# A change to a kernel

A Trainium2 kernel in Tile. Each change is traced through the code before it is run; then its result is given, and at the end why.

## The inputs

The reference program's inputs, by name, type and shape:

~~~text
L0_attn_x: float32 [4, 1024, 256]
L0_attn_w_qkv: float32 [768, 256]
L0_attn_w_proj: float32 [256, 256]
L0_attn_b_proj: float32 [256]
L0_attn_q_gamma: float32 [16]
L0_attn_q_beta: float32 [16]
L0_attn_k_gamma: float32 [16]
L0_attn_k_beta: float32 [16]
L0_ffn_w_gate: int32 [768, 256]
L0_ffn_w_up: int32 [768, 256]
L0_ffn_w_down: int32 [256, 768]
L1_attn_w_qkv: float32 [256, 768]
L1_attn_w_out: float32 [256, 256]
L1_attn_head_scales: float32 [8]
L1_ffn_norm_weight: float32 [256]
L1_ffn_router_weight: float32 [16, 256]
L1_ffn_router_bias: float32 [16]
L1_ffn_fc1_weight: float32 [12, 1024, 256]
L1_ffn_fc1_bias: float32 [12, 1024]
L1_ffn_fc2_weight: float32 [12, 256, 1024]
L1_ffn_fc2_bias: float32 [12, 256]
L1_ffn_constant_vectors: float32 [2, 256]
~~~

## The kernel

This version passes the check below. Parts that the changes do not touch are left out, as marked.

~~~python
from contextlib import ExitStack
import numpy as np
import concourse.bass as bass
import concourse.tile as tile
from concourse import mybir
from concourse._compat import with_exitstack
from concourse.masks import make_identity
F32 = mybir.dt.float32
BF16 = mybir.dt.bfloat16
I32 = mybir.dt.int32
AF = mybir.ActivationFunctionType
ALU = mybir.AluOpType
AX = mybir.AxisListType
PSUM = bass.MemoryType.PSUM
DRAM = bass.MemoryType.DRAM
P = 128
B, S, C = 4, 1024, 256
N = B * S
NT = N // P
TB = S // P
# ... lines 21 to 23 left out
FF1, E, EM, CAP = 1024, 16, 12, 512
ECH = CAP // P
NSLOT = EM * CAP
ROW = C + 4
NEG = -1.0e30
@with_exitstack
def postln_layers_kernel(ctx: ExitStack, tc: tile.TileContext, a: dict, out: bass.AP):
    nc = tc.nc
    const = ctx.enter_context(tc.tile_pool(name="const", bufs=1))
    dram = ctx.enter_context(tc.tile_pool(name="dram", bufs=1, space=DRAM))
    ident = const.tile([P, P], F32, name="ident")
    make_identity(nc, ident)
    mask_h = const.tile([P, P], BF16, name="mask_h")
    nc.gpsimd.memset(mask_h, 0.0)
    nc.gpsimd.affine_select(
        out=mask_h, in_=mask_h, pattern=[[-1, P]], compare_op=ALU.is_ge, fill=NEG, base=0, channel_multiplier=1
    )
    neg_half = const.tile([P, 1], F32, name="neg_half")
    nc.gpsimd.memset(neg_half, -0.5)
    ident_h = const.tile([P, P], BF16, name="ident_h")
    nc.vector.tensor_copy(ident_h, ident)
    ones_h = const.tile([P, P], BF16, name="ones_h")
    nc.gpsimd.memset(ones_h, 1.0)
    disp_d = dram.tile([NSLOT + 2 * N, ROW], F32, name="disp_d")
    acc_d = dram.tile([N + CAP, C], F32, name="acc_d")
    acc_rows = acc_d[0:N, :].rearrange("(p t) d -> p t d", t=NT)
    before = const.tile([P, P], F32, name="before")
    nc.gpsimd.memset(before, 1.0)
    nc.gpsimd.affine_select(
        out=before, in_=before, pattern=[[1, P]], compare_op=ALU.is_gt, fill=0.0, base=0, channel_multiplier=-1
    )
    ones = const.tile([P, P], F32, name="ones")
    nc.gpsimd.memset(ones, 1.0)
    eidx_i = const.tile([P, E], I32, name="eidx_i")
    nc.gpsimd.iota(eidx_i, pattern=[[1, E]], base=-E, channel_multiplier=0)
    eidx = const.tile([P, E], F32, name="eidx")
# ... lines 60 to 67 stand in the diff
    def transpose_to(dst, src, pool, name):
        n = dst.shape[1]
        pt = pool.tile([P, 512], F32, tag="m", name=name)
        for i in range(n):
            nc.tensor.transpose(pt[:, i * P : (i + 1) * P], src(i), ident)
        nc.any.tensor_copy(dst, pt[:, : n * P].rearrange("p (n q) -> p n q", n=n))
    def inv_std(work, var, n, name, rs=None):
        if rs is None:
            rs = work.tile([P, n], F32, tag="rstd", bufs=4, name=f"rs_{name}")
        nc.gpsimd.tensor_scalar(rs, var, 1e-5, None, ALU.add)
        nc.gpsimd.tensor_tensor(rs, rs, neg_half.to_broadcast([P, n]), ALU.pow)
        return rs
    def normalise(x, mean, rs):
        nc.vector.tensor_scalar(x, x, mean, rs, ALU.subtract, ALU.mult)
    with ExitStack() as main:
        ps_s = main.enter_context(tc.tile_pool(name="ps_s", bufs=6, space=PSUM))
        ps_av = main.enter_context(tc.tile_pool(name="ps_av", bufs=1, space=PSUM))
        ps_m = main.enter_context(tc.tile_pool(name="ps_m", bufs=1, space=PSUM))
        wp = main.enter_context(tc.tile_pool(name="wp", bufs=1))
        act = main.enter_context(tc.tile_pool(name="act", bufs=1))
        only_first = ExitStack()
        fa = only_first.enter_context(tc.tile_pool(name="fa", bufs=1, side="right"))
# ... lines 90 to 93 left out
        def later(n, fn):
            due.append((now_at[0] + n, fn))
        def tick():
            now_at[0] += 1
            run = [f for at, f in due if at <= now_at[0]]
            due[:] = [d for d in due if d[0] > now_at[0]]
            for f in run:
                f()
        def flush():
            while due:
                tick()
        def bank(name, big):
            if big:
                return ps_s.tile([P, 512], F32, tag="s", name=name)
            return ps_m.tile([P, 512], F32, tag="m", name=name)
        def load_xin(b, j, name):
            t = fa.tile([P, 2, 256], F32, tag="xin", bufs=2, name=f"xin{name}_{b}_{j}")
            lo = b * S + j * 256
            nc.sync.dma_start(t, a["xT"][:, lo : lo + 256].rearrange("(c p) n -> p c n", p=P))
            return t
        w0 = fa.tile([P, 2, 3 * C], F32, name="w0")
# ... lines 115 to 132 left out
        gc, gs, bt = [], [], []
# ... lines 134 to 163 left out
        def project_qk(b, pr, first=False):
            def piece(j, big):
# ... lines 166 to 168 left out
                        fa.tile([P, TB, 2, 8], F32, tag="ss", bufs=1, name=f"ss_{b}_{pr}"),
# ... lines 170 to 185 left out
                def squares():
                    sq = fa.tile([P, 512], F32, tag="sq", bufs=1, name=f"sq0_{b}_{pr}_{j}")
                    nc.gpsimd.tensor_tensor(sq, x, x, ALU.mult)
                    def sums():
# ... lines 190 to 196 left out
                if first:
                    squares()()
                    if j == 3:
                        flat = ss.rearrange("p t s h -> p (t s h)")
# ... lines 201 to 203 left out
                else:
                    def start():
                        sums = squares()
# ... lines 207 to 211 left out
        def project_v(b):
            def piece(j, big):
                xin = load_xin(b, j, "v")
                ps = bank(f"v0_{b}_{j}", big)
                for i in range(2):
                    for c in range(2):
                        nc.tensor.matmul(
                            ps[:, i * 256 : (i + 1) * 256],
                            xin[:, c, i * P : (i + 1) * P],
                            w0[:, c, 512:768],
                            start=c == 0,
                            stop=c == 1,
                        )
                nc.scalar.copy(va0[:, 2 * j : 2 * j + 2, :, 0:D0], ps.rearrange("p (t h d) -> p t h d", t=2, h=H0))
# ... lines 226 to 232 left out
        def stash_qk(b, pr):
            kept = {}
            def piece(j, big):
                if j == 0:
                    kept["x"] = act.tile([P, TB * 256], F32, tag="va1", bufs=1, name=f"xs_{b}_{pr}")
                    kept["ss"] = act.tile([P, TB * 16], F32, tag="k1", bufs=G1, name=f"sss_{b}_{pr}")
                xin = load_xin(b, j, f"k{pr}")
                ps = bank(f"qk0_{b}_{pr}_{j}", big)
                for i in range(2):
                    for c in range(2):
                        nc.tensor.matmul(
                            ps[:, i * 256 : (i + 1) * 256],
                            xin[:, c, i * P : (i + 1) * P],
                            w0[:, c, pr * 256 : (pr + 1) * 256],
                            start=c == 0,
                            stop=c == 1,
                        )
                x = kept["x"][:, j * 512 : (j + 1) * 512]
                nc.scalar.copy(x, ps)
                def squares():
                    sq = act.tile([P, 512], F32, tag="q1", bufs=G1, name=f"sqs_{b}_{pr}_{j}")
                    nc.gpsimd.tensor_tensor(sq, x, x, ALU.mult)
                    ss = kept["ss"][:, j * 32 : (j + 1) * 32]
                    later(1, lambda: nc.vector.tensor_reduce(ss, sq.rearrange("p (h d) -> p h d", d=D0), AX.X, ALU.add))
                def store():
                    nc.sync.dma_start(qk_d[b, pr], kept["x"])
                    nc.sync.dma_start(ss_d[b, pr], kept["ss"])
                later(1, squares)
                if j == 3:
                    later(3, store)
            return [lambda big, j=j: piece(j, big) for j in range(4)]
        def stash_v(b):
            def piece(j, big):
                xin = load_xin(b, j, "v")
                ps = bank(f"v0_{b}_{j}", big)
                for i in range(2):
                    for c in range(2):
                        nc.tensor.matmul(
                            ps[:, i * 256 : (i + 1) * 256],
                            xin[:, c, i * P : (i + 1) * P],
                            w0[:, c, 512:768],
                            start=c == 0,
                            stop=c == 1,
                        )
                x = act.tile([P, 512], F32, tag="nmT", bufs=2, name=f"vs_{b}_{j}")
                nc.scalar.copy(x, ps)
                later(1, lambda: nc.sync.dma_start(v_d[b][:, j * 512 : (j + 1) * 512], x))
            return [lambda big, j=j: piece(j, big) for j in range(4)]
        def load_heads(b, pr):
            xr = fa.tile([P, TB, 2, 8, D0], F32, tag="xr", bufs=1, name=f"xr_{b}_{pr}")
            ss = fa.tile([P, TB, 2, 8], F32, tag="ss", bufs=1, name=f"ss_{b}_{pr}")
            heads[b, pr] = (xr, ss)
            flat = ss.rearrange("p t s h -> p (t s h)")
# ... lines 286 to 294 left out
        def load_v(b):
            def piece(j):
                x = fa.tile([P, 2, 256], F32, tag="xin", bufs=2, name=f"vl_{b}_{j}")
                nc.sync.dma_start(x.rearrange("p c n -> p (c n)"), v_d[b][:, j * 512 : (j + 1) * 512])
                nc.scalar.copy(
                    va0[:, 2 * j : 2 * j + 2, :, 0:D0], x.rearrange("p t (h d) -> p t h d", h=H0)
                )
            return [lambda big, j=j: piece(j) for j in range(4)]
        class Maxima:
            def __init__(self, b, g, engines):
# ... lines 305 to 330 left out
                def steps():
# ... lines 332 to 342 left out
            def turn(self, s, u, big=False, name=""):
                pt = bank(f"pt{s}_{self.b}_{self.g}_{u}{name}", big)
# ... lines 345 to 365 left out
        class Attend:
# ... lines 367 to 382 left out
            def values(self, i):
# ... lines 384 to 386 left out
                for h in range(4):
                    nc.tensor.matmul(
# ... lines 389 to 392 left out
                        stop=kt == TB - 1,
                    )
                if kt == TB - 1:
                    self.avs[qb] = act.tile([P, 512], F32, tag="avs", bufs=2, name=f"avs0_{self.b}_{self.g}_{qb}")
                    nc.scalar.copy(self.avs[qb], self.av)
            def unload(self, qb, big=False):
                pt = bank(f"pto_{self.b}_{self.g}_{qb}", big)
                for t in range(4):
                    nc.tensor.transpose(pt[:, t * P : (t + 1) * P], self.avs[qb][:, t * P : (t + 1) * P], ident)
                p4 = pt.rearrange("p (t h d) -> p t h d", t=4, h=4)
                rc = act.tile([P, 4, 4], F32, tag="rc", bufs=2, name=f"rc_{self.b}_{self.g}_{qb}")
                nc.vector.reciprocal(rc, p4[:, :, :, D0])
                nc.vector.tensor_tensor(
                    self.oq[:, 4 * qb : 4 * qb + 4, 64 * self.g : 64 * self.g + 64].rearrange(
                        "p t (h d) -> p t h d", h=4
                    ),
                    p4[:, :, :, 0:D0],
                    rc.unsqueeze(3).to_broadcast([P, 4, 4, D0]),
                    ALU.mult,
                )
        xs = {}
        def load_x(b, t):
            x = act.tile([P, C], F32, tag="x", bufs=2 * TB, name=f"x_{b}_{t}")
# ... lines 416 to 422 stand in the diff
            x, mv = xs[b, t], mvs[b]
            nc.vector.tensor_tensor(x, ps, x, ALU.add)
            st = act.tile([P, 6], F32, tag="bnst", bufs=4, name=f"st_{name}_{b}_{t}")
            nc.vector.bn_stats(st, x)
            nc.vector.bn_aggr(mv[:, t % 2], st)
            if t % 2:
# ... lines 429 to 434 stand in the diff
                        open_rows.discard(key)
                    later(1, rows)
                open_rows.add(key)
                later(1, root)
        def out_project(b, oqs, w, name):
            oTs = {}
            def turn(h, c, big):
                if c == 0:
                    oTs[h] = act.tile([P, 2, 512], F32, tag="hT", bufs=1, name=f"oT{name}_{b}_{h}")
                pt = bank(f"pt{name}_{b}_{h}_{c}", big)
                for i in range(4):
                    nc.tensor.transpose(
                        pt[:, i * P : (i + 1) * P], oqs[b][:, 4 * h + i, c * P : (c + 1) * P], ident
                    )
                nc.scalar.copy(oTs[h][:, c, :], pt)
            def project(j, big):
                ps = bank(f"pp{name}_{b}_{j}", big)
                for i in range(2):
                    q = slice((2 * j + i) % 4 * P, ((2 * j + i) % 4 + 1) * P)
                    for c in range(2):
                        nc.tensor.matmul(
                            ps[:, i * 256 : (i + 1) * 256], oTs[j // 2][:, c, q], w[:, c, :], start=c == 0, stop=c == 1
                        )
                for i in range(2):
                    add_residual(b, 2 * j + i, ps[:, i * 256 : (i + 1) * 256], name)
            out = []
            for h in range(2):
                out += [lambda big, h=h, c=c: turn(h, c, big) for c in range(2)]
                out += [lambda big, j=j: project(j, big) for j in (2 * h, 2 * h + 1)]
            return out
        def turn_x(b, j, name, big):
            assert (b, j) not in open_rows
            d = act.tile([P, 2, 256], F32, tag="xT", bufs=2, name=f"xT{name}_{b}_{j}")
            pt = bank(f"ptx{name}_{b}_{j}", big)
            for c in range(2):
                for i in range(2):
                    o = (2 * c + i) * P
                    nc.tensor.transpose(pt[:, o : o + P], xs[b, 2 * j + i][:, c * P : (c + 1) * P], ident)
            nc.scalar.copy(d.rearrange("p c n -> p (c n)"), pt)
            return d
        def ffn0(b):
            xT, hT = {}, {}
            def turn(j, big):
                xT[j] = turn_x(b, j, "f", big)
            def gate_up(j, f, big):
# ... lines 480 to 482 left out
                for i, w in enumerate((wg, wu)):
                    for c in range(2):
                        nc.tensor.matmul(
                            ps[:, i * 256 : (i + 1) * 256],
                            w[:, c, f * P : (f + 1) * P],
                            xT[j][:, c, :],
# ... lines 489 to 493 left out
                nc.vector.scalar_tensor_tensor(sg, sg, 1.0, ps[:, 0:256], ALU.add, ALU.mult)
                nc.vector.tensor_tensor(hT[j][:, f, :], ps[:, 256:512], sg, ALU.mult)
            def down(j, i, big):
                dn = bank(f"dn_{b}_{j}_{i}", big)
# ... lines 498 to 502 left out
                        start=f == 0,
                        stop=f == FF0 // P - 1,
                    )
                add_residual(b, 2 * j + i, dn[:, :C], "f")
            out = [lambda big: turn(0, big)]
            for j in range(4):
                out += [lambda big, j=j, f=f: gate_up(j, f, big) for f in range(FF0 // P)]
                if j < 3:
# ... lines 511 to 554 stand in the diff
                pl = bank(f"pl_{b}_{j}", big)
                for i in range(2):
# ... lines 557 to 583 stand in the diff
            name = f"{b}" if part is None else f"{b}{'ab'[part]}"
            v = {}
            def small(key, w=n, dt=F32):
                v[key] = act.tile([P, w], dt, tag=f"v_{key}", bufs=1, name=f"{key}_{name}")
                return v[key]
            def over_e(t):
                return t.unsqueeze(2).to_broadcast([P, n, E])
            def logits():
# ... lines 592 to 676 stand in the diff
                    v["cv"] = cvs
                    return
# ... lines 679 to 694 stand in the diff
                    for other in sent:
                        tc.declare_no_dep(ins.ins, other, reason="different rows")
                    sent.append(ins.ins)
            def base(t):
                x, u = xs[b, first + t], first + t
                nc.vector.scalar_tensor_tensor(
                    x, v["st", t // 2][:, t % 2, 0:C], v["we"][:, t, 0:1], x, ALU.mult, ALU.add
                )
                for k in range(2):
                    nc.vector.scalar_tensor_tensor(
                        x, v["cv"][:, k], v["we"][:, t, 1 + k : 2 + k], x, ALU.mult, ALU.add
                    )
                based.append(nc.sync.dma_start(acc_rows[:, b * TB + u, :], x).ins)
                if b + 2 < B:
                    load_x(b + 2, u)
# ... lines 710 to 717 stand in the diff
                return out
            out += [lambda i=i: stage(i) for i in range(n // 2)] + [lambda t=t: send(t) for t in range(n)]
            return out, [lambda t=t: base(t) for t in range(n)]
        sent, based = [], []
        def wait(big):
            pass
        qTs, kTs, va1 = {}, {}, {}
        def project1(b):
            xT = {}
            def turn(j, big):
                if j == 0:
# ... lines 729 to 731 left out
                    va1[b] = act.tile([P, TB, C], F32, tag="va1", bufs=1, name=f"va1_{b}")
                xT[j] = turn_x(b, j, "a", big)
            def piece(j, s, big):
                ps = bank(f"p1_{b}_{j}_{s}", big)
                for i in range(2):
                    for c in range(2):
                        if s == 2:
                            lhs, rhs = xT[j][:, c, i * P : (i + 1) * P], w1v[:, c, :]
                        else:
                            lhs, rhs = (w1qf, w1k)[s][:, c, i * P : (i + 1) * P], xT[j][:, c, :]
                        nc.tensor.matmul(ps[:, i * 256 : (i + 1) * 256], lhs, rhs, start=c == 0, stop=c == 1)
                if s == 2:
                    nc.scalar.copy(va1[b][:, 2 * j : 2 * j + 2, :].rearrange("p t c -> p (t c)"), ps)
                else:
                    for g in range(G1):
                        to = (qTs, kTs)[s][b, g][:, j * 256 : (j + 1) * 256]
                        nc.scalar.copy(to, ps[:, g * 256 : (g + 1) * 256])
# ... lines 749 to 755 left out
        class Maxima1:
# ... lines 757 to 789 left out
            def turn(self, u):
                pt = ps_s.tile([P, S], BF16, tag="s", name=f"ptm_{self.b}_{self.g}_{u}")
# ... lines 792 to 796 left out
        class Attend1:
# ... lines 798 to 856 left out
            def unload(self, qb):
                pt = [ps_s.tile([P, 512], F32, tag="s", name=f"pto1_{self.b}_{self.g}_{qb}_{k}") for k in range(2)]
# ... lines 859 to 874 left out
        oq0, oq1, ends = {}, {}, {}
        both_pool = (nc.gpsimd, nc.gpsimd)
        def first_units(b):
            oq0[b] = act.tile([P, TB, C], F32, tag="oq", bufs=2, name=f"oq0_{b}")
            last = None
            for g in range(G0):
# ... lines 881 to 918 left out
                last = at
# ... lines 920 to 923 left out
        def second_units(b):
            oq1[b] = act.tile([P, TB, C], F32, tag="oq", bufs=2, name=f"oq1_{b}")
# ... lines 926 to 935 left out
            last = None
            for g in range(G1):
# ... lines 938 to 960 left out
                last, now = at, nxt
            last.values(11)
            last.unload(1)
        def weave(units, n, pieces, big, mid=(), at=0, side=(), side_at=0, rate=1):
            mid, side = list(mid), list(side)
            done, total = 0, len(pieces) + len(mid)
            for u, _ in enumerate(units):
                tick()
                for _ in range(rate if u >= side_at else 0):
                    if side:
                        side.pop(0)()
                if u >= at and mid:
                    mid.pop(0)(big)
                    done += 1
                    continue
                left = len(pieces)
                while left and (done < total * (u + 1) // n):
                    pieces.pop(0)(big)
                    done, left = done + 1, left - 1
            for piece in pieces:
                piece(big)
                tick()
            for step in side:
                step()
                tick()
# ... lines 986 to 999 left out
        def dequant(src, name, n, scale):
# ... lines 1001 to 1006 left out
            def convert(k):
# ... lines 1008 to 1010 left out
                later(1, lambda: nc.vector.tensor_scalar_mul(wf, wf, scale))
            return w, [load, lambda: None] + [lambda k=k: convert(k) for k in range(4)]
        w1q = wp.tile([P, 2, H1, D1], F32, name="w1q")
        nc.scalar.dma_start(w1q.rearrange("p c h d -> p c (h d)"), a["w1q"].rearrange("(c p) f -> p c f", p=P))
        w1qf = w1q.rearrange("p c h d -> p c (h d)")
        w1k = wp.tile([P, 2, C], F32, name="w1k")
        nc.scalar.dma_start(w1k, a["w1k"].rearrange("(c p) f -> p c f", p=P))
        w1v = wp.tile([P, 2, C], F32, name="w1v")
        nc.scalar.dma_start(w1v, a["w1v"].rearrange("(c p) f -> p c f", p=P))
        w1o = wp.tile([P, 2, C], F32, name="w1o")
        nc.scalar.dma_start(w1o, a["w1o"].rearrange("(c p) f -> p c f", p=P))
        dirs = wp.tile([P, H1, 3], F32, name="dirs")
        nc.scalar.dma_start(dirs.rearrange("p h d -> p (h d)"), a["dirs"].partition_broadcast(P))
        hsc = wp.tile([P, H1], F32, name="hsc")
        nc.scalar.dma_start(hsc, a["hs"].partition_broadcast(P))
        dhs = wp.tile([P, H1, 3], F32, name="dhs")
        wdir = wp.tile([P, H1, 3], F32, name="wdir")
        wsum = wp.tile([P, H1], F32, name="wsum")
        def geometric(c):
            if c == 0:
                nc.vector.tensor_tensor(dhs, dirs, hsc.unsqueeze(2).to_broadcast([P, H1, 3]), ALU.mult)
            nc.vector.tensor_tensor(wdir, w1q[:, c, :, 0:3], dirs, ALU.mult)
            nc.vector.tensor_reduce(wsum, wdir, AX.X, ALU.add)
            nc.vector.tensor_tensor(wdir, dhs, wsum.unsqueeze(2).to_broadcast([P, H1, 3]), ALU.mult)
            nc.vector.tensor_scalar_mul(w1q[:, c], w1q[:, c], float(D1) ** -0.5)
            nc.vector.tensor_tensor(w1q[:, c, :, 0:3], w1q[:, c, :, 0:3], wdir, ALU.add)
        wr = wp.tile([P, 2, E], F32, name="wr")
# ... lines 1038 to 1045 stand in the diff
                empty["z"] = z = act.tile([P, ECH, ROW], F32, tag="hT", bufs=1, name="empty")
                nc.gpsimd.memset(z, 0.0)
                none = act.tile([P, ECH], I32, tag="v_none", bufs=1, name="none")
                nc.gpsimd.iota(none, pattern=[[P, ECH]], base=N, channel_multiplier=1)
                nc.gpsimd.tensor_copy(z[:, :, ROW - 1].bitcast(I32), none)
            elif e < EM:
                to = disp_d[e * CAP : (e + 1) * CAP, :].rearrange("(c p) d -> p c d", p=P)
                nc.sync.dma_start(to, empty["z"])
            else:
                rest = acc_d[N : N + CAP, :].rearrange("(c p) d -> p c d", p=P)
                based.append(nc.sync.dma_start(rest, empty["z"][:, :, 0:C]).ins)
        early = project_v(0) + project_qk(0, 1)
        for i in range(16):
            for red in [groups[0].head(i, h) for h in range(4)]:
                red()
            tick()
            groups[1].rotate(5)
            if i == 8:
                groups[0].close(0)
            if i == 10:
                groups[0].turn(0, 0, name="a")
            elif 12 <= i:
                groups[1].turn((i - 12) // 2, i % 2)
# ... lines 1069 to 1075 stand in the diff
        wu, steps = dequant("wu", "wu", 2, 0.5 / 127.0)
        prep += steps
        wd, steps = dequant("wd", "wd", 6, 1.0 / 127.0)
        prep += steps
# ... lines 1080 to 1086 stand in the diff
            stash += (stash_v(b) if b > 1 else []) + stash_qk(b, 0) + stash_qk(b, 1)
        weave(
            first_units(0), 64, [wait, wait] + stash, False, [lambda big: load_heads(1, 0)], 30, [f for f in prep if f], 0
        )
        flush()
        straight(project_v(1))
        load_heads(1, 1)
        for t in range(TB):
            load_x(1, t)
        weave(first_units(1), 64, first_end(0) + ffn0(0) + project1(0), False, [lambda big: load_heads(2, 0)], 30)
        for b in (1, 2):
            ffn = ffn0(b)
            ends_b = first_end(b)
            weave(
                second_units(b - 1),
# ... lines 1102 to 1105 left out
            weave(
# ... lines 1107 to 1112 left out
                dispatch(b - 1, False),
# ... lines 1114 to 1124 left out
        loaded = [load_expert(e, nc.sync) for e in range(2)]
        cvs = tail.tile([P, 2, C], F32, name="cvs")
        nc.sync.dma_start(cvs.rearrange("p k c -> p (k c)"), a["cv"].partition_broadcast(P))
        b1 = mw.tile([P, EM, FF1 // P], F32, name="b1")
        nc.sync.dma_start(b1.rearrange("p e f -> p (e f)"), a["b1"])
        b2 = mw.tile([P, EM, C], F32, name="b2")
        nc.sync.dma_start(b2.rearrange("p e c -> p (e c)"), a["b2"].partition_broadcast(P))
        weave(second_units(2), 36, first_end(3) + ffn0(3), True)
# ... lines 1133 to 1159 stand in the diff
    ps_m = ctx.enter_context(tc.tile_pool(name="ps_pt", bufs=2, space=PSUM))
    mo = ctx.enter_context(tc.tile_pool(name="mo", bufs=1))
    must = mybir.DependencyInfo(mybir.DependencyClass.Sync, mybir.DependencyReason.DATA)
    def load_rows(e):
        dm = mo.tile([P, ECH, ROW], F32, tag="dm", bufs=2, name=f"dm_{e}")
        n = ECH if e else 1
        for c in range(0, ECH, n):
            lo = e * CAP + c * P
            ins = nc.sync.dma_start(
                dm[:, c : c + n], disp_d[lo : lo + n * P, :].rearrange("(c p) d -> p c d", p=P)
            )
            for other in sent:
                tc.add_manual_dep(ins.ins, other.name, must, reason="rows of all tokens")
        return dm
    added = [[]]
    rows = [load_rows(0)]
    for e in range(EM):
        f1, f2 = loaded[e]
        dm = rows[e]
        if e + 1 < EM:
            rows.append(load_rows(e + 1))
        w = mo.tile([P, ECH], F32, tag="w", bufs=2, name=f"w_{e}")
        nc.vector.scalar_tensor_tensor(w, dm[:, :, C], float(e - EM), dm[:, :, C + 1], ALU.is_equal, ALU.mult)
        nc.vector.tensor_tensor(w, w, dm[:, :, C + 2], ALU.add)
        dmT = mo.tile([P, 2, CAP], F32, tag="dmT", bufs=2, name=f"dmT_{e}")
# ... lines 1185 to 1193 left out
            ph = ps_big.tile([P, S], F32, tag="big", name=f"ph_{e}_{f}")
# ... lines 1195 to 1209 left out
        for c in range(ECH):
# ... lines 1211 to 1215 left out
            ins = nc.gpsimd.indirect_dma_start(
                out=acc_d,
                out_offset=bass.IndirectOffsetOnAxis(ap=dm[:, c, C + 3 : C + 4].bitcast(I32), axis=0),
# ... lines 1219 to 1224 left out
            for other in added[e] if e else based:
                tc.add_manual_dep(ins.ins, other.name, must, reason="the same rows")
# ... lines 1227 to 1229 left out
    GRP = 4
    xo = []
    for t0 in range(0, NT, GRP):
        x = mo.tile([P, GRP, C], F32, tag="xo", bufs=NT // GRP, name=f"xo_{t0}")
        ins = nc.sync.dma_start(x, acc_rows[:, t0 : t0 + GRP, :])
        for other in added[EM]:
            tc.add_manual_dep(ins.ins, other.name, must, reason="all experts' rows")
        xo.append(x)
    done = []
    def finish(x, mv, rs, sh, t0):
        last = t0 + GRP == NT
        for t in range(GRP):
# ... lines 1242 to 1245 left out
            if t % 2 and last:
                lo = t0 + t - 1
# ... lines 1248 to 1251 left out
    for k, x in enumerate(xo):
        t0 = k * GRP
        mv = mo.tile([P, GRP, 2], F32, tag="mvo", bufs=4, name=f"mvo_{t0}")
        for t in range(GRP):
            st = mo.tile([P, 6], F32, tag="bnst", bufs=4, name=f"st_o_{t0 + t}")
            nc.vector.bn_stats(st, x[:, t])
            nc.vector.bn_aggr(mv[:, t], st)
        rs = inv_std(mo, mv[:, :, 1], GRP, f"o_{t0}")
# ... lines 1260 to 1266 left out
def _arrays(i):
    f = np.float32
    x = np.asarray(i["L0_attn_x"]).reshape(N, C)
    half = D0 // 2
    inv_freq = f(1.0) / np.power(f(10000.0), np.arange(half, dtype=f) / f(half))
    ang = np.outer(np.arange(S, dtype=f), inv_freq).astype(f)
    cos, sin = np.cos(ang).astype(f), np.sin(ang).astype(f)
    dirs = np.array([[(h >> 2 & 1) * 2 - 1, (h >> 1 & 1) * 2 - 1, (h & 1) * 2 - 1] for h in range(H1)], f)
    dirs = (dirs / np.sqrt(f(3.0))).astype(f)
    w1 = np.asarray(i["L1_attn_w_qkv"])
    w0 = np.asarray(i["L0_attn_w_qkv"]).T
    w0 = np.concatenate([w0[:, k : k + C // 2] for k in (0, C, C // 2, C + C // 2)] + [w0[:, 2 * C :]], 1)
    arrays = {
        "x": x,
        "xT": x.T,
        "w0qkv": w0,
        "w0p": np.asarray(i["L0_attn_w_proj"]).T,
        "b0p": np.asarray(i["L0_attn_b_proj"]),
        "gamma": np.concatenate([np.asarray(i["L0_attn_q_gamma"]), np.asarray(i["L0_attn_k_gamma"])]),
        "beta": np.concatenate([np.asarray(i["L0_attn_q_beta"]), np.asarray(i["L0_attn_k_beta"])]),
        "cos": np.concatenate([cos, cos], 1),
        "sin": np.concatenate([-sin, sin], 1),
        "wg": np.asarray(i["L0_ffn_w_gate"]).T,
        "wu": np.asarray(i["L0_ffn_w_up"]).T,
        "wd": np.asarray(i["L0_ffn_w_down"]).T,
        "w1q": w1[:, :C],
        "w1k": w1[:, C : 2 * C],
        "w1v": w1[:, 2 * C :],
        "w1o": np.asarray(i["L1_attn_w_out"]),
# ... lines 1296 to 1301 stand in the diff
        "b1": np.asarray(i["L1_ffn_fc1_bias"]).reshape(EM, FF1 // P, P).transpose(2, 0, 1).reshape(P, -1),
        "fc2": np.asarray(i["L1_ffn_fc2_weight"]).transpose(0, 2, 1),
        "b2": np.asarray(i["L1_ffn_fc2_bias"]).reshape(-1),
        "cv": np.asarray(i["L1_ffn_constant_vectors"]).reshape(-1),
    }
    return {k: np.ascontiguousarray(v) for k, v in arrays.items()}
def kernel(**inputs):
    import concourse.bacc as bacc
# ... lines 1310 to 1316 left out
    out = nc.dram_tensor("out_0", (N, C), F32, kind="ExternalOutput").ap()
# ... lines 1318 to 1320 left out
    return r.results[0]["out_0"].reshape(B, S, C)
~~~

## The check

Each version is built for the chip and then run in the instruction-level simulator with its race detector on. The run must end, and the outputs must be finite and agree with the reference within bounds. A version can fail by a data race, a semaphore race, a deadlock, NaN or inf, wrong values, a read of memory that it has not written, or a refusal by the build. The simulator fills memory that was never written with NaN and refuses most reads of bytes that still belong to an earlier tile. Tile gives a tile its slot at its first write; tiles of one tag take their slots in the order in which the code first writes them, while other ready work may be reordered; a deadlock over slots is found when the kernel is built. The race detector takes semaphore waits and drains, with what follows from them, as order. Queue order serves between TensorE's matmuls and transposes, except in the row-tile case below; on another engine it does not order a compute instruction's write after an earlier compute instruction's read, whatever the distance. It also counts as data races, when nothing orders them, two engines on one PSUM bank and 32-partition quadrant, reads included; two matmuls from different row tiles of one tiling mode into one bank and quadrant; and two Pool instructions in which different Q7 cores both read or both write the same 16 partitions, the cores being counted from each operand's start partition. A wait on an engine's compute instruction covers its earlier compute instructions. Most reads of SBUF or PSUM bytes last written under another tensor's name are refused, padding included.

## Change 1, to the kernel above

~~~diff
--- before.py
+++ after.py
@@ -60,8 +60,9 @@
     nc.vector.tensor_copy(eidx, eidx_i)
     tok_i = const.tile([P, NT], I32, name="tok_i")
     nc.gpsimd.iota(tok_i, pattern=[[1, NT]], base=0, channel_multiplier=NT)
-    tok_f = const.tile([P, NT], F32, name="tok_f")
-    nc.vector.tensor_copy(tok_f, tok_i)
+    none_f = const.tile([P, 2, NT], F32, name="none_f")
+    for k in range(2):
+        nc.vector.tensor_scalar_add(none_f[:, k], tok_i, float(NSLOT + k * N))
     count = const.tile([P, E], F32, name="count")
     nc.gpsimd.memset(count, 0.0)
     spacer = const.tile([P, 1], F32, name="spacer")
@@ -416,7 +417,7 @@
             nc.sync.dma_start(x, a["x"][(b * TB + t) * P : (b * TB + t + 1) * P, :])
             xs[b, t] = x
             later(4, lambda x=x: nc.gpsimd.tensor_tensor(x, x, b0p, ALU.add))
-        mvs, open_rows = {}, set()
+        mvs, rrs, open_rows = {}, {}, set()
         def add_residual(b, t, ps, name):
             if t % 2 == 0:
                 mvs[b] = act.tile([P, 2, 2], F32, tag="mv", bufs=4, name=f"mv_{name}_{b}_{t}")
@@ -429,6 +430,13 @@
                 key = (b, t // 2)
                 def root():
                     rs = inv_std(act, mv[:, :, 1], 2, f"{name}_{b}_{t}")
+                    if name == "a1":
+                        if t == 1:
+                            rrs[b] = act.tile([P, TB], F32, tag="rr", bufs=2, name=f"rr_{b}")
+                        rr = rrs[b][:, t - 1 : t + 1]
+                        nc.gpsimd.tensor_tensor(rr, rs, rs, ALU.mult)
+                        nc.gpsimd.tensor_tensor(rr, rr, mv[:, :, 1], ALU.mult)
+                        inv_std(act, rr, 2, f"rms_{b}_{t}", rr)
                     def rows():
                         for i in range(2):
                             normalise(xs[b, t - 1 + i], mv[:, i, 0:1], rs[:, i : i + 1])
@@ -511,44 +519,15 @@
                     out.append(lambda big, j=j: turn(j + 1, big))
                 out += [lambda big, j=j, i=i: down(j, i, big) for i in range(2)]
             return out
-        lgs, rrs, routed = {}, {}, set()
+        lgs, routed = {}, set()
         def late_tile(b, shape, dt, tag, bufs, name):
             if b < B - 2:
                 return act.tile(shape, dt, tag=tag, bufs=1, name=name)
             return tail.tile(shape, dt, tag=tag, bufs=bufs, name=name)
-        def route(b, apart=False):
-            xns, xnT = {}, {}
-            def stats(j, big):
-                assert (b, j) not in open_rows
-                if j == 0:
-                    rrs[b] = act.tile([P, TB], F32, tag="rr", bufs=2, name=f"rr_{b}")
-                ms = act.tile([P, 2], F32, tag="ms", bufs=2, name=f"ms_{b}_{j}")
-                mv = act.tile([P, 2, 2], F32, tag="mv", bufs=4, name=f"mvr_{b}_{j}")
-                for i in range(2):
-                    st = act.tile([P, 6], F32, tag="bnst", bufs=4, name=f"st_r_{b}_{j}_{i}")
-                    nc.vector.bn_stats(st, xs[b, 2 * j + i])
-                    nc.vector.bn_aggr(mv[:, i], st)
-                nc.vector.tensor_tensor(ms, mv[:, :, 0], mv[:, :, 0], ALU.mult)
-                nc.vector.tensor_tensor(ms, ms, mv[:, :, 1], ALU.add)
-                def root():
-                    rr = inv_std(act, ms, 2, f"rms_{b}_{j}", rrs[b][:, 2 * j : 2 * j + 2])
-                    def rows():
-                        xn = late_tile(b, [P, 2, ROW], F32, "xn", 12, f"xn_{b}_{j}")
-                        xns[j] = xn
-                        for i in range(2):
-                            x = xs[b, 2 * j + i]
-                            nc.vector.scalar_tensor_tensor(xn[:, i, 0:C], x, rr[:, i : i + 1], nw, ALU.mult, ALU.mult)
-                    later(1, rows)
-                later(1, root)
+        def route(b):
+            xT = {}
             def turn(j, big):
-                xn = xns[j]
-                xnT[j] = d = act.tile([P, 2, 256], F32, tag="xT", bufs=2, name=f"xnT_{b}_{j}")
-                pt = bank(f"ptn_{b}_{j}", big)
-                for c in range(2):
-                    for i in range(2):
-                        o = (2 * c + i) * P
-                        nc.tensor.transpose(pt[:, o : o + P], xn[:, i, c * P : (c + 1) * P], ident)
-                nc.scalar.copy(d.rearrange("p c n -> p (c n)"), pt)
+                xT[j] = turn_x(b, j, "n", big)
             def logits(j, big):
                 if j == 0:
                     lgs[b] = act.tile([P, TB, E], F32, tag="lg", bufs=1, name=f"lg_{b}")
@@ -557,27 +536,19 @@
                     for c in range(2):
                         nc.tensor.matmul(
                             pl[:, i * E : (i + 1) * E],
-                            xnT[j][:, c, i * P : (i + 1) * P],
+                            xT[j][:, c, i * P : (i + 1) * P],
                             wr[:, c, :],
                             start=c == 0,
                             stop=c == 1,
                         )
                 routed.add((b, j))
-                nc.vector.tensor_tensor(
-                    lgs[b][:, 2 * j : 2 * j + 2, :],
-                    pl[:, : 2 * E].rearrange("p (t e) -> p t e", t=2),
-                    rb.unsqueeze(1).to_broadcast([P, 2, E]),
-                    ALU.add,
-                )
-            st, tu, lo = [
-                [lambda big, j=j, f=f: f(j, big) for j in range(4)] for f in (stats, turn, logits)
-            ]
-            if apart:
-                return st, tu, lo
-            out = [st[0], wait, wait, tu[0]]
-            for j in range(1, 4):
-                out += [st[j], lo[j - 1], wait, tu[j]]
-            return out + [lo[3]]
+                for i in range(2):
+                    t = 2 * j + i
+                    nc.vector.scalar_tensor_tensor(
+                        lgs[b][:, t, :], pl[:, i * E : (i + 1) * E], rrs[b][:, t : t + 1], rb, ALU.mult, ALU.add
+                    )
+            tu, lo = [[lambda big, j=j, f=f: f(j, big) for j in range(4)] for f in (turn, logits)]
+            return tu, lo
         def dispatch(b, big, part=None):
             n = TB if part is None else TB // 2
             first = 0 if part is None else part * n
@@ -592,85 +563,73 @@
                 return lgs[b][:, first : first + n, :]
             eidx_b = eidx.unsqueeze(1).to_broadcast([P, n, E])
             rows = slice(b * TB + first, b * TB + first + n)
-            def softmax0():
+            def choose(k):
                 assert (b, (first + n) // 2 - 1) in routed
                 lg = logits()
-                red = small("red")
-                nc.vector.tensor_reduce(red, lg, AX.X, ALU.max)
-                nc.vector.tensor_tensor(lg, lg, over_e(red), ALU.subtract)
-                nc.scalar.activation(lg, lg, AF.Exp)
-            def softmax1():
-                lg, red = logits(), v["red"]
-                nc.vector.tensor_reduce(red, lg, AX.X, ALU.add)
-                nc.vector.reciprocal(red, red)
-                nc.vector.tensor_tensor(lg, lg, over_e(red), ALU.mult)
-                t = late_tile(b, [P, 2, ROW], F32, "xn", 12, f"oh_{name}").rearrange("p i d -> p (i d)")
-                for k, key in enumerate(("oh0", "oh1", "scr", "cum")):
-                    v[key] = t[:, k * n * E : (k + 1) * n * E].rearrange("p (t e) -> p t e", t=n)
-            def choose(k):
-                lg, o = logits(), v[f"oh{k}"]
-                g, i = small(f"g{k}"), small(f"ei{k}")
+                if k == 0:
+                    t = late_tile(b, [P, 2, ROW], F32, "xn", 12, f"oh_{name}").rearrange("p i d -> p (i d)")
+                    for i, key in enumerate((("oh", 0), ("oh", 1), "both", "cum")):
+                        v[key] = t[:, i * n * E : (i + 1) * n * E].rearrange("p (t e) -> p t e", t=n)
+                    for key in ("g", "ei", "pk", "keep", "w", "step"):
+                        v[key] = act.tile([P, 2, n], F32, tag=f"v_{key}", bufs=1, name=f"{key}_{name}")
+                g, i, o = v["g"][:, k], v["ei"][:, k], v["oh", k]
                 nc.vector.tensor_reduce(g, lg, AX.X, ALU.max)
                 nc.vector.tensor_tensor(o, lg, over_e(g), ALU.is_equal)
                 nc.vector.tensor_tensor(o, o, eidx_b, ALU.mult)
                 nc.vector.tensor_reduce(i, o, AX.X, ALU.min)
                 nc.vector.tensor_tensor(o, eidx_b, over_e(i), ALU.is_equal)
                 if k == 0:
-                    nc.vector.tensor_scalar(v["scr"], o, -1.0, 1.0, ALU.mult, ALU.add)
-                    nc.vector.tensor_tensor(lg, lg, v["scr"], ALU.mult)
-                    nc.vector.tensor_tensor(lg, lg, o, ALU.subtract)
+                    nc.vector.scalar_tensor_tensor(lg, o, NEG, lg, ALU.mult, ALU.add)
+                else:
+                    nc.vector.tensor_tensor(v["w"][:, 1], g, v["g"][:, 0], ALU.subtract)
+                    nc.vector.memset(v["w"][:, 0], 1.0)
+                    nc.scalar.activation(v["w"][:, 1], v["w"][:, 1], AF.Exp)
             def queue():
-                both, cum = v["scr"], v["cum"]
-                nc.vector.tensor_tensor(both, v["oh0"], v["oh1"], ALU.add)
+                both, cum = v["both"], v["cum"]
+                nc.vector.tensor_tensor(both, v["oh", 0], v["oh", 1], ALU.add)
                 nc.vector.tensor_copy(cum[:, 0], count)
                 for t in range(n):
                     nc.vector.tensor_tensor(cum[:, t + 1] if t + 1 < n else count, cum[:, t], both[:, t], ALU.add)
             def positions():
-                flat = v["scr"].rearrange("p t e -> p (t e)")
+                flat = v["both"].rearrange("p t e -> p (t e)")
                 pos = bank(f"pos_{name}", big)[:, : n * E]
                 nc.tensor.matmul(pos, before, flat, start=True, stop=False)
                 nc.tensor.matmul(pos, ones, v["cum"].rearrange("p t e -> p (t e)"), start=False, stop=True)
                 nc.vector.tensor_copy(flat, pos)
-                v["pos"] = v["scr"]
-            def slots(k):
-                pk, keep, w, tr = small(f"pk{k}"), small("keep"), small(f"w{k}"), small("tr")
-                scr, step = logits(), small("step")
-                nc.vector.tensor_tensor(scr, v["pos"], v[f"oh{k}"], ALU.mult)
-                nc.vector.tensor_reduce(pk, scr, AX.X, ALU.add)
+            def slots():
+                pk, keep, w, ei, step = [v[key] for key in ("pk", "keep", "w", "ei", "step")]
+                for k, scr in enumerate((logits(), v["cum"])):
+                    nc.vector.tensor_tensor(scr, v["both"], v["oh", k], ALU.mult)
+                    nc.vector.tensor_reduce(pk[:, k], scr, AX.X, ALU.add)
+                none = none_f[:, :, rows]
                 nc.vector.tensor_scalar(keep, pk, float(CAP), None, ALU.is_lt)
-                nc.vector.tensor_tensor(w, v[f"g{k}"], keep, ALU.mult)
-                nc.vector.tensor_scalar(step, v[f"ei{k}"], -float(EM), None, ALU.is_ge)
+                nc.vector.tensor_tensor(w, w, keep, ALU.mult)
+                nc.vector.tensor_scalar(step, ei, -float(EM), None, ALU.is_ge)
                 nc.vector.tensor_tensor(keep, keep, step, ALU.mult)
-                nc.vector.tensor_scalar_add(tr, tok_f[:, rows], float(NSLOT + k * N))
-                nc.vector.scalar_tensor_tensor(pk, v[f"ei{k}"], float(CAP), pk, ALU.mult, ALU.add)
-                nc.vector.scalar_tensor_tensor(pk, pk, float(NSLOT), tr, ALU.add, ALU.subtract)
+                nc.vector.scalar_tensor_tensor(pk, ei, float(CAP), pk, ALU.mult, ALU.add)
+                nc.vector.scalar_tensor_tensor(pk, pk, float(NSLOT), none, ALU.add, ALU.subtract)
                 nc.vector.tensor_tensor(pk, pk, keep, ALU.mult)
-                nc.vector.tensor_tensor(pk, pk, tr, ALU.add)
-                si = act.tile([P, n], I32, tag=f"v_si{k}", bufs=2, name=f"si{k}_{name}")
-                nc.vector.tensor_copy(si, pk)
-                v[f"si{k}"] = si
+                v["si"] = si = act.tile([P, 2, n], I32, tag="v_si", bufs=2, name=f"si_{name}")
+                nc.vector.tensor_tensor(si, pk, none, ALU.add)
             def weights():
-                gs, gz = small("gs"), small("gz")
-                w = [v["w0"], v["w1"]]
-                nc.vector.tensor_tensor(gs, w[0], w[1], ALU.add)
+                gs, gz, w = small("gs"), small("gz"), v["w"]
+                nc.vector.tensor_tensor(gs, w[:, 0], w[:, 1], ALU.add)
                 nc.vector.tensor_scalar(gz, gs, 0.0, None, ALU.is_le)
                 nc.vector.tensor_tensor(gs, gs, gz, ALU.add)
                 nc.vector.reciprocal(gs, gs)
-                for k in range(2):
-                    nc.vector.tensor_tensor(w[k], w[k], gs, ALU.mult)
-                we = act.tile([P, n, 3], F32, tag="v_we", bufs=3, name=f"we_{name}")
-                wo = act.tile([P, n, 3], F32, tag="v_wo", bufs=1, name=f"wo_{name}")
+                nc.vector.tensor_tensor(w, w, gs.unsqueeze(1).to_broadcast([P, 2, n]), ALU.mult)
+                v["meta"] = meta = act.tile([P, n, 4], F32, tag="v_meta", bufs=1, name=f"meta_{name}")
+                nc.vector.tensor_copy(meta[:, :, 0], v["ei"][:, 0])
+                nc.vector.tensor_tensor(meta[:, :, 1], w[:, 0], w[:, 1], ALU.subtract)
+                nc.vector.tensor_copy(meta[:, :, 2], w[:, 1])
+                nc.vector.tensor_copy(meta[:, :, 3].bitcast(I32), tok_i[:, rows])
+                v["we"] = we = act.tile([P, n, 3], F32, tag="v_we", bufs=3, name=f"we_{name}")
+                wo = v["oh", 1][:, :, 1:4]
                 for k, t in enumerate((we, wo)):
                     nc.vector.tensor_tensor(
-                        t, v[f"oh{k}"][:, :, 1:4], w[k].unsqueeze(2).to_broadcast([P, n, 3]), ALU.mult
+                        t, v["oh", k][:, :, 1:4], w[:, k].unsqueeze(2).to_broadcast([P, n, 3]), ALU.mult
                     )
                 nc.vector.tensor_tensor(we, we, wo, ALU.add)
-                meta = act.tile([P, n, 4], F32, tag="v_meta", bufs=1, name=f"meta_{name}")
-                nc.vector.tensor_copy(meta[:, :, 0], v["ei0"])
-                nc.vector.tensor_tensor(meta[:, :, 1], w[0], w[1], ALU.subtract)
-                nc.vector.tensor_copy(meta[:, :, 2], w[1])
-                nc.vector.tensor_copy(meta[:, :, 3].bitcast(I32), tok_i[:, rows])
-                v["we"], v["meta"] = we, meta
                 if b < B - 2:
                     v["cv"] = fa.tile([P, 2, C], F32, tag="xin", bufs=2, name=f"cv_{name}")
                 else:
@@ -679,16 +638,16 @@
                 nc.sync.dma_start(v["cv"].rearrange("p k c -> p (k c)"), a["cv"].partition_broadcast(P))
             def stage(i):
                 v["st", i] = st = late_tile(b, [P, 2, ROW], F32, "xn", 12, f"row_{name}_{i}")
+                nc.vector.tensor_copy(st[:, :, C:ROW], v["meta"][:, 2 * i : 2 * i + 2, :])
                 for t in (2 * i, 2 * i + 1):
                     r, u = st[:, t % 2, :], first + t
                     nc.vector.scalar_tensor_tensor(r[:, 0:C], xs[b, u], rrs[b][:, u : u + 1], nw, ALU.mult, ALU.mult)
-                    nc.vector.tensor_copy(r[:, C:ROW], v["meta"][:, t, :])
             def send(t):
                 for k in range(2):
                     nc.gpsimd.memset(spacer, 0.0)
                     ins = nc.gpsimd.indirect_dma_start(
                         out=disp_d,
-                        out_offset=bass.IndirectOffsetOnAxis(ap=v[f"si{k}"][:, t : t + 1], axis=0),
+                        out_offset=bass.IndirectOffsetOnAxis(ap=v["si"][:, k, t : t + 1], axis=0),
                         in_=v["st", t // 2][:, t % 2, :],
                         in_offset=None,
                     )
@@ -710,8 +669,7 @@
             def both_steps(t):
                 send(t)
                 base(t)
-            out = [softmax0, softmax1, lambda: choose(0), lambda: choose(1), queue, positions]
-            out += [lambda: slots(0), lambda: slots(1), weights]
+            out = [lambda: choose(0), lambda: choose(1), queue, positions, slots, weights]
             if b < B - 2:
                 for i in range(n // 2):
                     out += [lambda i=i: stage(i), lambda i=i: both_steps(2 * i), lambda i=i: both_steps(2 * i + 1)]
@@ -1038,8 +996,12 @@
         nc.scalar.dma_start(wr, a["wr"].rearrange("(c p) e -> p c e", p=P))
         rb = wp.tile([P, E], F32, name="rb")
         nc.scalar.dma_start(rb, a["rb"].partition_broadcast(P))
+        nwc = wp.tile([P, 2], F32, name="nwc")
+        nc.scalar.dma_start(nwc, a["nwc"])
         nw = wp.tile([P, C], F32, name="nw")
         nc.scalar.dma_start(nw, a["nw"].partition_broadcast(P))
+        def router():
+            nc.vector.tensor_tensor(wr, wr, nwc.unsqueeze(2).to_broadcast([P, 2, E]), ALU.mult)
         empty = {}
         def empty_slots(e):
             if e < 0:
@@ -1069,7 +1031,7 @@
             elif early and i != 4:
                 early.pop(0)(False)
         assert not early
-        prep = [lambda t=t: load_x(0, t) for t in range(TB)] + [lambda: geometric(0), lambda: geometric(1)]
+        prep = [lambda t=t: load_x(0, t) for t in range(TB)] + [lambda: geometric(0), lambda: geometric(1), router]
         prep += [lambda: empty_slots(-1)] + [lambda: None] * 3 + [lambda e=e: empty_slots(e) for e in range(EM + 1)]
         wg, steps = dequant("wg", "wg", 2, 1.0 / 127.0)
         prep += steps
@@ -1080,7 +1042,9 @@
         def first_end(b):
             return [lambda big: ends[b](big)] + out_project(b, oq0, w0p, "a0")
         def second_end(b):
-            return out_project(b, oq1, w1o, "a1") + route(b)
+            tu, lo = route(b)
+            out = out_project(b, oq1, w1o, "a1") + [wait, tu[0], wait]
+            return out + [lo[0], tu[1], wait, lo[1], tu[2], wait, lo[2], tu[3], wait, lo[3]]
         cut = 19
         stash = []
         for b in range(1, B):
@@ -1133,27 +1097,35 @@
         out2 = second_end(2)
         straight(out2[:8] + project1(3))
         out3 = out_project(3, oq1, w1o, "a1")
-        st, tu, lo = route(3, True)
+        tu, lo = route(3)
         steps2, sums2 = dispatch(2, True)
-        weave(second_units(3), 23, out2[8:], True, out3[:4] + st[:2], 30, steps2, 18)
+        weave(second_units(3), 23, out2[8:], True, out3[:4] + tu[:2], 30, steps2, 18)
         flush()
+        for piece in lo[:2] + out3[4:6]:
+            piece(True)
+        steps, sums = dispatch(3, True, 0)
+        last = out3[6:]
+        steps.pop(0)()
+        last[0](True)
+        steps.pop(0)()
+        last[1](True)
+        tick()
+        steps.pop(0)()
+        steps.pop(0)()
+        tick()
+        tu[2](True)
+        steps.pop(0)()
+        tick()
+        tu[3](True)
+        steps.pop(0)()
+        lo[2](True)
+        lo[3](True)
+        sums2 += sums
+        more, sums = dispatch(3, True, 1)
+        for step in steps + more:
+            step()
         ordered.close()
-        for piece in tu[:2] + out3[4:6] + lo[:2] + out3[6:]:
-            piece(True)
-            tick()
-        steps, sums = dispatch(3, True, 0)
-        sums2 += sums
-        for step in steps:
-            step()
-            tick()
-        flush()
-        for piece in st[2:]:
-            piece(True)
-        flush()
-        for piece in tu[2:] + lo[2:]:
-            piece(True)
-        steps, sums = dispatch(3, True, 1)
-        for step in steps + sums2 + sums:
+        for step in sums2 + sums:
             step()
     ps_big = ctx.enter_context(tc.tile_pool(name="ps_ph", bufs=2, space=PSUM))
     ps_av = ctx.enter_context(tc.tile_pool(name="ps_py", bufs=2, space=PSUM))
@@ -1296,6 +1268,7 @@
         "hs": np.asarray(i["L1_attn_head_scales"]),
         "dirs": dirs.reshape(-1),
         "nw": np.asarray(i["L1_ffn_norm_weight"]),
+        "nwc": np.asarray(i["L1_ffn_norm_weight"]).reshape(2, P).T,
         "wr": np.asarray(i["L1_ffn_router_weight"]).T,
         "rb": np.asarray(i["L1_ffn_router_bias"]),
         "fc1": np.asarray(i["L1_ffn_fc1_weight"]).transpose(0, 2, 1),
~~~

### Trace

1. The hunks in order.
 - `tok_f` becomes `none_f` [P, 2, NT], written by two `tensor_scalar_add` from `tok_i`.
 - `rrs` moves up. `root()` now fills `rrs[b]` (tag "rr", 2 bufs) on Pool when `name == "a1"`.
 - `route` loses `stats`, the normalised copy and the tags "ms" and "mvr". It transposes `xs` through `turn_x` and applies `rr` and `rb` after the matmul.
 - `dispatch` drops the softmax, joins the two choices into [P, 2, n] tiles, packs "oh", "both" and "cum" into one "xn" tile, and makes `si` [P, 2, n].
 - `stage` and `send` index the new tiles, and `out` has 6 steps before the stages.
 - `nwc` and `router()` scale `wr`. `second_end` has 21 pieces instead of 25.
 - The tail for batch 3 is rewritten and `ordered.close()` comes later. The host adds "nwc".

2. `none_f[:, k]` = tok + 6144 + 4096k, at most 14335, exact in fp32. The Trainium skill says VectorE converts integer operands and is exact below 2^24. The old `tr` had the same value. Both halves are written before `none_f[:, :, rows]` is read.

3. Is the new `rr` the old RMS factor? `rows` does only (x − mean)·rs, so the new row has mean about 0 and mean square var·rs². `root` forms rs·rs·var, and `inv_std(act, rr, 2, ..., rr)` adds 1e-5 and takes the power −0.5. The old `ms` was mean² + var of the normalised row, and the difference is rounding. `rr` is first written by the mult of `rs`, so the in-place calls read written bytes. All operands are SBUF, which suits Pool, and each core stays on its own partitions.

4. Is `rrs[b]` made before use? Roots run for t = 1, 3, 5, 7 in that order; t == 1 allocates, and each root fills columns t−1 and t. A root runs before its `rows`, and only `rows` takes the key out of `open_rows`; `turn_x` asserts that key is absent, so `logits` finds its columns written. For the slots, rr_2 takes the place of rr_0 and rr_3 that of rr_1. `dispatch(b - 1, False)` is called for batches 0 and 1 before those allocations.

5. Router algebra: old (x·rr·nw)@wr + rb, new rr·(x@(nw·wr)) + rb. `nw.reshape(2, P).T` gives nwc[p, c] = nw[128c+p], the row layout of `wr`. `router` stands in `prep`, whose side steps all run in the first weave, long before any `logits`, and Tile orders its DVE write after the two loads. The registration of inputs at lines 1310 to 1316 is left out.

6. `logits` reads `pl` from PSUM as in0, with `rrs[b][:, t:t+1]` and `rb` in SBUF: one PSUM tensor input, which is legal. The start of i = 1 clears bits of the bank, not the data of i = 0, and the i = 0 group is finished by then.

7. Order in `second_end`: project 0 to 3 are indices 2, 3, 6, 7; `tu` are 9, 12, 15, 18; `lo` are 11, 14, 17, 20. Each `lo[j]` precedes `tu[j+1]`, so "xT" (2 bufs) needs one slot for this list, as `xnT` did before. The old `stats` asserts stood at 8, 12, 16, 20. Could `tu[2]` at 15 or `tu[3]` at 18 come too early? Projects 2 and 3 are 9 and 11 pieces back, at least the spacing that index 8 had from project 0. The calls at lines 1102 to 1112 are left out; lo3 moves from 25th to 21st, earlier in any list that is otherwise the same.

8. The weave with `second_units(3)`: 13 pieces plus 6 mid give total 19, n = 23. All pieces are gone when 19(u+1)//23 reaches 13, at u = 15, so lo3 is done before `choose(0)` at u = 18. `steps2` has 6 + 4 + 8 = 18 steps. Mid, one per unit from 30, runs two turns, project 0 at 32, project 1 at 33, tu0 at 34, tu1 at 35. Project 0's root runs in tick 33 and rows in tick 34, before tu0; project 1's rows run in tick 35, before tu1. The old `st[:2]` had the same assertion at these places.

9. Tail. After `flush`, lo0 and lo1 free both xT slots; `choose(0)` of part 0 needs (3, 1) in `routed`, which lo1 added. Project 2, `choose(1)`, project 3, tick: both roots. `queue`, `positions`, tick: both rows. Then tu2, `slots`, tick, tu3, `weights`, lo2, lo3. Both asserts hold, `rrs` columns 4 to 7 are written, and `due` is empty, so no flush is missed. Six pops leave two stages and four sends. Part 1 asserts (3, 3), added by lo3.

10. Choice and weights: `g`, `ei` and `oh` follow the old rule; adding o·NEG removes the first choice and stays finite. w = (1, exp(g1 − g0)) has the softmax ratio, and `weights` divides by the kept sum, so the common factor cancels; gs = 0 is still turned into 1. `meta` columns keep their meaning.

11. `slots`: is anything overwritten while needed? `logits()` is scratch for k = 0, and lg was last read in `choose(1)`. `cum` is scratch for k = 1, after the `positions` matmul has read it, and Tile orders that. `both` holds the positions copied from PSUM and is only read. `lgs[3]` columns 0:4 are scratch while lo2 and lo3 write 4:8. The int32 output of `tensor_tensor(si, pk, none, ALU.add)` takes exact integers.

12. Slots of "xn": 4·8·16 = 512 floats fit in 2·260 = 520. For batches 0 and 1 one buffer serves: the last read of oh is in `weights`, before `stage(0)`, and each row tile is read by `both_steps` before the next stage. In `tail`: 5 for batch 2, 3 for each half of batch 3, 11 of 12, all held until `base`. "v_we" holds 3 of 3. "v_meta" of part 0 is read by its stages before part 1 writes. "v_si" has two, and sends of earlier parts precede.

13. `wo` writes `v["oh", 1][:, :, 1:4]` over its own input elementwise, and `we` adds it afterwards on DVE. `stage` writes C:ROW and 0:C of both rows before `send` reads them. Space: `none_f` adds 128 bytes and `nwc` a small tile, while "ms" and "v_wo" go.

14. `ordered.close()` comes later. What `ordered` holds is in left-out lines; nothing between the old and new place opens a pool. The batch 2 dispatch already ran its stages and sends inside it.

15. No fault stands. The riskiest access is `rrs[b]` read in `logits` and the batch 3 interleaving; the assert in `turn_x` and the two ticks before tu2 close it. A small doubt remains over near-tied logits rounding differently and over the left-out weave arguments. The forecast is that it should pass.

Verdict before the run: it passes the check (chance of passing: 85 in 100).

### Result

The version passed the check. It also gave the right result on a Trainium2 chip.

## Why change 1 passed

A near version deadlocked:

~~~text
DeadlockException: Deadlock detected!
Tile ss_3_0_9197 (needed by I-9198, InstDMACopy from kernel.py::287) is waiting for a slot of tag 'ss' of pool 'fa' (bufs=1); all of that tag's slots are held by ss_2_1_6540.
Tile xTn_0_1_8511 (needed by I-8517, InstTensorCopy from kernel.py::481) is waiting for a slot of tag 'xT' of pool 'act' (bufs=2); all of that tag's slots are held by xTf_1_2_7742, xTn_0_0_8432.
Tile pt1_2_2_1_8535 (needed by I-8536, InstMatmult from kernel.py::348) is waiting for a slot of tag 'm' of pool 'ps_m' (bufs=1); all of that tag's slots are held by ptxn_0_1_8512.
[cut]
~~~

From that version to this one:

~~~diff
--- before.py
+++ after.py
@@ -1044,6 +1044,6 @@
         def second_end(b):
             tu, lo = route(b)
-            out = out_project(b, oq1, w1o, "a1") + [wait, tu[0], wait, tu[1]]
-            return out + [lo[0], tu[2], lo[1], tu[3], lo[2], wait, lo[3]]
+            out = out_project(b, oq1, w1o, "a1") + [wait, tu[0], wait]
+            return out + [lo[0], tu[1], wait, lo[1], tu[2], wait, lo[2], tu[3], wait, lo[3]]
         cut = 19
         stash = []
~~~

The tight place is the order of the router pieces in `second_end`. `turn_x` takes a PSUM tile from `bank`, then copies it into an "xT" tile of two bufs, a tag that `ffn0` also uses (`xTf`). `xT[0]` is freed only by the matmuls of `lo[0]`, which need a bank too. With `big` false that bank is tag "m", with one buf.

The near version wrote `tu[1]` before `lo[0]`. Its message shows the result: `xTn_0_1`, needed by the copy I-8517, waits for an "xT" slot held by `xTf_1_2` and `xTn_0_0`, while `ptxn_0_1` holds the only "m" slot until that copy runs. `lo[0]`, the reader that frees `xTn_0_0`, is written later and needs "m" too. The message names `pt1_2_2_1` as an "m" waiter, not `lo[0]`, and is cut, so that link is likely. The readers of `xTf_1_2` in `gate_up` must be stuck as well; that they also wait for "m" is likely, since the lines that take their bank are left out.

The passing line, `[lo[0], tu[1], wait, lo[1], tu[2], wait, lo[2], tu[3], wait, lo[3]]`, has each `lo[j]` before `tu[j+1]`. The router list then holds one xT tile at a time and leaves the other slot to `ffn0`. The deciding rule, that a slot is given at first write in code order, comes from the stated check, and the cycle from the message, apart from those likely links.

The trace in hindsight. The forecast was right. Step 7 decided it: each `lo[j]` precedes `tu[j+1]`, so xT "needs one slot for this list". It did not count `xTf` tiles as sharing the tag, nor the single "m" bank held until the copy, which together make that order necessary; step 15 instead named `rrs[b]` as the riskiest access. Two details are false, and neither bears on the result: step 1 calls "mvr" a tag, but it is a tile name under tag "mv", which stays; and step 12 says that all 11 "xn" tiles in `tail` are held until `base`, but the three oh tiles are last read in `weights`. Steps 5, 7 and 14 rested on left-out lines (inputs at registration, weave calls, the contents of `ordered`), which the pass settles for this build, along with the doubt over near-tied logits.

To carry over. When pieces that share a two-slot SBUF tag and a one-slot PSUM tag are reordered or interleaved with another list, check that, where both slots are held, the reader freeing one of them is written before the next producer, which holds the bank until it gets a slot.
